# A change to a kernel

A Trainium2 kernel in raw Bass. Each change is traced through the code before it is run; then its result is given, and at the end why.

## The inputs

The reference program's inputs, by name, type and shape:

~~~text
x: float32 [8, 128, 128]
ctx_768: float32 [8, 128, 96]
L0_xattn_Wv: float32 [64, 128]
L0_xattn_bv: float32 [64]
L0_xattn_Wt: float32 [64, 96]
L0_xattn_bt: float32 [64]
L0_ffn_w_gate: float32 [384, 128]
L0_ffn_w_up: float32 [384, 128]
L0_ffn_w_down: float32 [128, 384]
L1_xattn_Wq: float32 [128, 1024]
L1_xattn_Wk: float32 [96, 1024]
L1_xattn_Wv: float32 [96, 1024]
L1_xattn_Wout: float32 [1024, 128]
L1_xattn_bout: float32 [128]
L1_ffn_gate_w: float32 [128, 8]
L1_ffn_gate_b: float32 [8]
L1_ffn_w1: float32 [8, 128, 512]
L1_ffn_b1: float32 [8, 512]
L1_ffn_w2: float32 [8, 512, 128]
L1_ffn_b2: float32 [8, 128]
~~~

## The kernel

This version passes the check below. Parts that the changes do not touch are left out, as marked.

~~~python
import concourse.bass as bass
from concourse import mybir
from contextlib import ExitStack
def xattn_ffn_two_layers(nc, x, ctx_768, L0_xattn_Wv, L0_xattn_bv, L0_xattn_Wt, L0_xattn_bt, L0_ffn_w_gate,
                         L0_ffn_w_up, L0_ffn_w_down, L1_xattn_Wq, L1_xattn_Wk, L1_xattn_Wv, L1_xattn_Wout,
                         L1_xattn_bout, L1_ffn_gate_w, L1_ffn_gate_b, L1_ffn_w1, L1_ffn_b1, L1_ffn_w2,
                         L1_ffn_b2, out):
    fp32, fp32r, u32 = mybir.dt.float32, mybir.dt.float32r, mybir.dt.uint32
    ALU, ACT, AX = mybir.AluOpType, mybir.ActivationFunctionType, mybir.AxisListType
    P = 128
    NB, S, D = x.shape
    C = ctx_768.shape[2]
    T = NB * S
    HALF = T // 2
# ... lines 15 to 18 left out
    NBLK = D // BLK
    NH = L1_xattn_Wq.shape[1] // P
    DH = P
    NE, _, F1 = L1_ffn_w1.shape
    FC1 = F1 // P
    assert S == P and D == P and T == 1024 and NH % 2 == 0 and NE % 2 == 0
# ... lines 25 to 36 left out
    with es:
        def sb(name, shape, dt=fp32):
            return es.enter_context(nc.sbuf_tensor(name, shape, dt))
# ... lines 40 to 43 left out
        ones = sb("ones", [P, P])
# ... lines 45 to 47 left out
        xs = sb("xs", [P, NB, D])
        xn = sb("xn", [P, NB, D])
        xnT = sb("xnT", [P, T])
# ... lines 51 to 63 left out
        wv0 = sb("wv0", [HD, D])
# ... lines 65 to 77 left out
        bout = sb("bout", [1, D])
        A_hi = sb("A_hi", [D, NH + 1, C], fp32r)
        A_lo = sb("A_lo", [D, NH + 1, C], fp32r)
        BW = D + 1
        Bh = sb("Bh", [C + 1, NH, BW])
        Acur_hi = sb("Acur_hi", [D, 2, C], fp32r)
        Acur_lo = sb("Acur_lo", [D, 2, C], fp32r)
        qT_hi = sb("qT_hi", [C + 1, 2, T], fp32r)
        qT_lo = sb("qT_lo", [C, 2, T], fp32r)
        tmax = sb("tmax", [P, NB])
        Z = sb("Z", [P, C + CH], fp32r)
        rsum = sb("rsum", [P, 2, CH])
        O = sb("O", [C + 1, 2, HALF])
        P_hi = sb("P_hi", [P, NB, HALF], fp32r)
# ... lines 92 to 98 stand in the diff
        w1 = sb("w1", [D, NE, F1])
        w2 = sb("w2", [P, NE, FC1, D])
        w1_hi = sb("w1_hi", [D, 2, F1], fp32r)
        w1_lo = sb("w1_lo", [D, 2, F1], fp32r)
        w2_hi = sb("w2_hi", [P, 2, FC1 * D], fp32r)
        w2_lo = sb("w2_lo", [P, 2, FC1 * D], fp32r)
        b2 = sb("b2", [NE, D])
        logit = sb("logit", [P, NB, NE])
        top = sb("top", [P, NB, 8])
        topi = sb("topi", [P, NB, 8], u32)
        topf = sb("topf", [P, NB, 8])
        iota_i = sb("iota_i", [P, NE], mybir.dt.int32)
# ... lines 111 to 118 left out
        gate_rows = R[:, 4 * T:6 * T].rearrange("p (a t) -> p a t", a=2)
        moeT = R[:, 6 * T:7 * T]
        term = R[:, 7 * T:8 * T]
        wq = w1[:, 0:2, :].rearrange("p a f -> p (a f)")
        wout = w1[:, 2:4, :].rearrange("p a f -> p (a f)").rearrange("p (h d) -> p h d", h=NH)
        wk, wv = R[0:C, 0:NH * DH], R[0:C, NH * DH:2 * NH * DH]
        vT, vsq, tT, tsq = (R[0:HD, (2 + i) * T:(3 + i) * T] for i in range(4))
        cosr = R[:, 6 * T:7 * T].rearrange("p (b d) -> p b d", b=NB)
        A32 = R[:, 7 * T:7 * T + NH * C].rearrange("p (h c) -> p h c", h=NH)
        hT = R[:, 8 * T:8 * T + 2 * (D + 2 * C)].rearrange("p (a c) -> p a c", a=2)
# ... lines 129 to 132 left out
        ps = es.enter_context(nc.psum_tensor("ps", [P, 8, HALF], fp32))
        def chunks(bank, n=CH):
            return ps[:, bank, 0:n * P].rearrange("p (b d) -> p b d", b=n)
        ld = {n: sem("ld_" + n) for n in ("x0", "x1", "ctx", "w0", "wf", "watt", "wout", "small", "w1", "w2")}
# ... lines 137 to 139 left out
        xT_ps, xT_ready, xT_hi_ready, xT_lo_ready = sem("xT_ps"), sem("xT_ready"), sem("xT_hi_ready"), sem("xT_lo_ready")
# ... lines 141 to 156 left out
        y_ps, rs_ready, y_added = sem("y_ps"), sem("rs_ready"), sem("y_added")
        bout_ps, bout_added = sem("bout_ps"), sem("bout_added")
        b1T_ps, b1T_ready, logit_ps, logit_read = sem("b1T_ps"), sem("b1T_ready"), sem("logit_ps"), sem("logit_read")
        dtop_ready, etop_ready, gates_ready, gT_ps, gT_ready, b2_ps = (
            sem("dtop_ready"), sem("etop_ready"), sem("gates_ready"), sem("gT_ps"), sem("gT_ready"), sem("b2_ps"))
# ... lines 162 to 170 left out
        ey_ps, term_ready, moe_init, moe_added = sem("ey_ps"), sem("term_ready"), sem("moe_init"), sem("moe_added")
# ... lines 172 to 184 left out
        NT = 2 * FC1
        HID_HI_DVE = (0, 2, 4, 6)
        HID_LO_POOL = (1, 5)
        HID_LO_DVE = tuple(s for s in range(NT) if s not in HID_LO_POOL)
        assert NT == NB
        def hid_split(e, s):
            if s in HID_LO_POOL:
                return hid_lo_pool, len(HID_LO_POOL) * e + HID_LO_POOL.index(s) + 1
            return hid_lo_dve, len(HID_LO_DVE) * e + HID_LO_DVE.index(s) + 1
        @block.sync
        def _(sp):
            def load(dst, src, s):
                sp.dma_start(dst, src).then_inc(s, 16)
            for h in range(2):
                load(xs[:, h * CH:(h + 1) * CH, :], x[h * CH:(h + 1) * CH].rearrange("b s d -> s b d"), ld[f"x{h}"])
            load(wt0[:, :], L0_xattn_Wt, ld["w0"])
            load(wv0[:, :], L0_xattn_Wv, ld["w0"])
            load(bt0[:, :], L0_xattn_bt.rearrange("(h o) -> h o", o=1), ld["w0"])
            load(bv0[:, :], L0_xattn_bv.rearrange("(h o) -> h o", o=1), ld["w0"])
            for i, w in enumerate((L0_ffn_w_gate, L0_ffn_w_up)):
                load(wf[:, i, :, :].rearrange("p (c n) k -> p c (n k)", c=FC0),
                     w.rearrange("(c p) d -> p c d", p=P), ld["wf"])
            load(wf[:, 2, :, :].rearrange("p n k -> p (n k)"), L0_ffn_w_down, ld["wf"])
# ... lines 208 to 214 stand in the diff
                load(w2[:, e, :, :], L1_ffn_w2[e].rearrange("(c p) d -> p c d", p=P), ld["w2"])
            sp.wait_ge(AB_ready, NH)
            load(w1[:, :, :], L1_ffn_w1.rearrange("e d f -> d e f"), ld["w1"])
            sp.wait_ge(gT_ready, 1)
            sp.dma_start(gates_dram[:, :], gatesT).then_inc(gates_stored, 16)
            sp.wait_ge(gates_stored, 16)
            for e in range(NE):
                if e >= 2:
                    sp.wait_ge(term_ready, 2 * (e - 1))
                sp.dma_start(gate_rows[:, e % 2, :], gates_dram[e:e + 1, :].to_broadcast([P, T])
                             ).then_inc(gate_row[e % 2], 16)
# ... lines 226 to 231 left out
        def _(pool):
            nc.gpsimd.memset(ident[:, :], 0.0)
            nc.gpsimd.memset(ones[:, :], 1.0)
# ... lines 235 to 240 left out
            nc.gpsimd.memset(A_hi[:, NH, :].bitcast(fp32), 0.0)
            nc.gpsimd.memset(A_lo[:, NH, :].bitcast(fp32), 0.0)
# ... lines 243 to 246 left out
            def rstd_pow(k):
                b = slice(0, NB) if k < 2 else slice((k % 2) * CH, (k % 2 + 1) * CH)
# ... lines 249 to 258 left out
            pool.wait_ge(ld["ctx"], 16)
# ... lines 260 to 264 left out
            pool.wait_ge(AB_ready, NH)
            nc.gpsimd.tensor_tensor(out=A_lo[:, 0:NH, :], in0=A32, in1=A_hi[:, 0:NH, :].bitcast(fp32),
# ... lines 267 to 276 left out
            pool.wait_ge(ld["w1"], 16)
            pool.wait_ge(ld["w2"], 16 * NE)
            w2_first = w2[:, 0:2, :, :].rearrange("p e c d -> p e (c d)")
            nc.gpsimd.tensor_copy(b1cur[:, :, :].rearrange("p a c -> p (a c)"), b1T[:, 0:2 * FC1])
# ... lines 281 to 306 left out
            with pool.Fori(0, NH // 2 - 1) as i:
                head(2 * i + 1, 1)
                head(2 * i + 2, 0)
            head(NH - 1, 1, stage=False)
            rstd_pow(4)
            rstd_pow(5)
            def hidden_lo(e, s):
                if s in HID_HI_DVE:
                    pool.wait_ge(hid_hi_dve, len(HID_HI_DVE) * e + HID_HI_DVE.index(s) + 1)
                else:
                    pool.wait_ge(hid_ready, NT * e + s + 1)
                nc.gpsimd.tensor_tensor(out=P_lo[:, s, :], in0=E[:, s, :], in1=P_hi[:, s, :].bitcast(fp32),
                                        op=ALU.subtract).then_inc(hid_lo_pool, 1)
# ... lines 320 to 328 left out
            def add_term(e, hf, first=False):
                pool.wait_ge(term_ready, 2 * e + hf + 1)
                if first:
                    pool.wait_ge(moe_init, hf + 1)
                else:
                    pool.wait_ge(moe_added, 2 * e + hf - 1)
                c = slice(hf * HALF, (hf + 1) * HALF)
                nc.gpsimd.tensor_tensor(out=moeT[:, c], in0=term[:, c], in1=moeT[:, c], op=ALU.add
                                        ).then_inc(moe_added, 1)
            def expert(e, buf, last=False):
                if not last:
                    w1_low(e + 1, 1 - buf)
                for s in range(NT):
                    if s in HID_LO_POOL:
                        hidden_lo(e, s)
                    if s == 0:
                        add_term(e - 1, 0)
                    if s == FC1:
                        add_term(e - 1, 1)
                        if not last:
                            w2_low(e + 1, 1 - buf)
            hidden_lo(0, HID_LO_POOL[0])
            pool.wait_ge(dtop_ready, 1)
            nc.gpsimd.tensor_tensor(out=etop[:, :], in0=base_e[:, :], in1=dtop[:, :], op=ALU.pow
                                    ).then_inc(etop_ready, 1)
# ... lines 354 to 361 stand in the diff
                expert(2 * i + 2, 0)
                expert(2 * i + 3, 1)
            expert(NE - 2, 0)
            expert(NE - 1, 1, last=True)
            add_term(NE - 1, 0)
            add_term(NE - 1, 1)
        @block.tensor
        def _(pe):
            mm, tr = nc.tensor.matmul, nc.tensor.transpose
            def transpose_half(k, h, bank):
                for j in range(CH):
# ... lines 373 to 376 left out
            pe.wait_ge(ld["ctx"], 16)
# ... lines 378 to 381 left out
            pe.wait_ge(ld["w0"], 64)
            tr(ps[0:C, 2, 0:HD], wt0[:, :], ident[0:HD, 0:HD])
            tr(ps[0:D, 2, HD:2 * HD], wv0[:, :], ident[0:HD, 0:HD]).then_inc(wT0_ps, 1)
            pe.wait_ge(wT0_ready, 1)
            for h in range(2):
                pe.wait_ge(ctxT_ready, h + 1)
                mm(ps[0:HD, 3 + h, :], wT0[0:C, 0, :], ctxT[:, h * HALF:(h + 1) * HALF], start=True, stop=True
# ... lines 389 to 391 left out
            def squared_norms(i, sq, bank):
                for b in range(NB):
                    j = mm(ps[:, bank, b:b + 1], sq[:, b * P:(b + 1) * P], ones[0:HD, 0:1],
# ... lines 395 to 397 left out
            for h in range(2):
                pe.wait_ge(xT_ready, h + 1)
                mm(ps[0:HD, 3 + h, :], wT0[:, 1, :], xnT[:, h * HALF:(h + 1) * HALF], start=True, stop=True
# ... lines 401 to 404 left out
            for b in range(NB):
                i = mm(ps[:, 5 + b // CH, (b % CH) * P:(b % CH + 1) * P], vT[:, b * P:(b + 1) * P],
# ... lines 407 to 411 left out
            for b in range(NB):
                i = mm(ps[:, b // CH, (b % CH) * P:(b % CH + 1) * P], rn[:, 0, b:b + 1].to_broadcast([P, P]),
# ... lines 414 to 416 left out
            pe.wait_ge(ld["watt"], 48)
            pe.wait_ge(ld["wout"], 16)
            def head_transposes(h):
# ... lines 420 to 422 left out
                cols = slice(h * DH, (h + 1) * DH)
                tr(ps[:, bank, 0:D], wq[:, cols], ident[:, :])
                tr(ps[:, bank, D:D + C], wk[:, cols], ident[0:C, 0:C])
                tr(ps[:, bank, D + C:D + 2 * C], wv[:, cols], ident[0:C, 0:C]).then_inc(hT_ps, 1)
            def head_products(h):
# ... lines 428 to 433 left out
                mm(ps[:, bank, 0:C], w[:, 0:D], w[:, D:D + C], start=True, stop=True)
                mm(ps[0:C, bank, P:P + D], w[:, D + C:D + 2 * C], wout[:, h, :], start=True, stop=True
                   ).then_inc(AB_ps, 1)
            head_transposes(0)
            for h in range(NH):
                if h + 1 < NH:
# ... lines 440 to 442 left out
            pe.wait_ge(AB_ready, NH)
# ... lines 444 to 449 left out
            pe.wait_ge(ld["small"], 80)
            tr(ps[:, 7, 0:NE * FC1], b1n[:, :], ident[0:NE * FC1, 0:NE * FC1]).then_inc(b1T_ps, 1)
            pe.wait_ge(b1T_ready, 1)
            def spread_max(k):
                pe.wait_ge(am_ready, k + 1)
                mm(ps[:, 7, 0:P], amax[:, k, 3:4].to_broadcast([P, P]), ident[:, :], start=True, stop=True
# ... lines 456 to 464 left out
            for j in range(4 * FC0):
                w, c, h = j // (2 * FC0), j // 2 % FC0, j % 2
                if j < 2:
                    pe.wait_ge(xT_ready, 2 + h + 1)
# ... lines 469 to 473 left out
                mm(ps[:, j % 5, :], wfT[:, w * FC0 + c, :], xnT[:, h * HALF:(h + 1) * HALF], start=True, stop=True
# ... lines 475 to 479 left out
            for b in range(NB):
                if b % CH == 0:
                    pe.wait_ge(no_ready, b // CH + 1)
                for c in range(FC0):
                    i = mm(ps[:, 5 + b // CH, (b % CH) * P:(b % CH + 1) * P], sig[:, c, b * P:(b + 1) * P],
# ... lines 485 to 488 left out
            mm(ps[:, 4, 0:D], ones[0:1, :], bout[:, :], start=True, stop=True).then_inc(bout_ps, 1)
            def project(head, f, hb):
                if f == 0:
                    pe.wait_ge(Acur_ready, head + 1)
                cols = slice(f * HALF, (f + 1) * HALF)
                o = ps[0:C, 6, :]
                mm(o, Acur_hi[:, hb, :], xnT_hi[:, cols], start=True, stop=False)
                mm(o, Acur_hi[:, hb, :], xnT_lo[:, cols], start=False, stop=False)
                mm(o, Acur_lo[:, hb, :], xnT_hi[:, cols], start=False, stop=True).then_inc(q_ps, 1)
            def max_tile(u, f, hb, n, first=False):
# ... lines 499 to 506 left out
                mm(ps[:, FIRST_MAX_BANKS[n % 4] if first else 2 + n % 2, :], qT_hi[0:C, hb, q0:q0 + P], ctxT_hi[0:C, kh * HALF:(kh + 1) * HALF],
                   start=True, stop=True).then_inc(max_ps, 1)
            def max_row(u):
                pe.wait_ge(z_ready, u + 1)
                for qc in range(CH):
                    i = mm(ps[0:C + 1, 7, qc * P:(qc + 1) * P], Z[:, qc:qc + C + 1], ident_r[:, :], start=True,
                           stop=True)
                i.then_inc(z_ps, 1)
            def score_tile(u, f, hb, t, first=False):
# ... lines 516 to 520 left out
                k, q, o = slice(t * P, (t + 1) * P), slice(f * HALF, (f + 1) * HALF), ps[:, t % 2, :]
                mm(o, ctxT_hi[:, k], qT_hi[:, hb, q], start=True, stop=False)
                mm(o, ctxT_hi[0:C, k], qT_lo[:, hb, q], start=False, stop=False)
                mm(o, ctxT_lo[:, k], qT_hi[0:C, hb, q], start=False, stop=True).then_inc(st_ps, 1)
            def output_chunk(u, f, t):
# ... lines 526 to 530 left out
                mm(o, ctx_hi[:, t, :], P_hi[:, t, :], start=(t == 0), stop=False)
                mm(o, ctx_lo[:, t, :], P_hi[:, t, :], start=False, stop=False)
                mm(o, ctx_hi[:, t, :], P_lo[:, t, :], start=False, stop=(t == NB - 1)).then_inc(pv_ps, 1)
            def y_place(f, j):
                return ps[:, 4 + f, j * BW:(j + 1) * BW] if j < CH - 1 else ps[:, 6, 0:BW]
            def project_out(u, head, f):
                pe.wait_ge(o_ready, u + 1)
                for j in range(CH):
                    i = mm(y_place(f, j), O[:, f, j * P:(j + 1) * P], Bh[:, bass.ds(head, 1), :].rearrange("p o d -> p (o d)"),
                           start=True, stop=True)
                i.then_inc(y_ps, 1)
            def unit(u, head, f, hb, first=False, second=False, n_next=2):
                n_max = 0
                for t in range(NB):
                    score_tile(u, f, hb, t, first)
                    if t == 0 and n_next == 2:
                        pe.wait_ge(q_lo_ready, u + 2)
                        if not (first or second):
                            pe.wait_ge(y_added, u - 1)
# ... lines 550 to 552 left out
                    if t == LAG and not (first or second):
                        pe.wait_ge(y_added, u - 1)
                    for k in range(2):
                        if n_next >= 1 and k < MAX_AT[t]:
# ... lines 557 to 562 left out
                    if n_next >= 1 and t == Z_AT:
                        max_row(u + 1)
                    if t == Y_AT and not first:
                        if n_next == 2:
# ... lines 567 to 570 left out
            pe.wait_ge(xT_lo_ready, 1)
# ... lines 572 to 576 left out
            pe.wait_ge(xT_lo_ready, 2)
# ... lines 578 to 581 left out
            unit(0, 0, 0, 0, first=True)
            unit(1, 0, 1, 0, second=True)
            with pe.Fori(0, NH // 2 - 1) as i:
                for k in range(4):
                    unit(4 * i + 2 + k, 2 * i + 1 + k // 2, k % 2, (k // 2 + 1) % 2)
            unit(2 * NH - 2, NH - 1, 0, 1, n_next=1)
            unit(2 * NH - 1, NH - 1, 1, 1, n_next=0)
            for t in range(NB - LAG, NB):
                output_chunk(2 * NH - 1, 1, t)
            transpose_half(3, 0, 7)
            project_out(2 * NH - 1, NH - 1, 1)
            def router():
# ... lines 594 to 602 stand in the diff
                for b in range(NB):
                    i = tr(ps[0:NE, 6 + b // CH, (b % CH) * P:(b % CH + 1) * P], gates[:, b, :], ident[:, :])
                i.then_inc(gT_ps, 1)
            def gate_bias():
                pe.wait_ge(gT_ready, 1)
                for h in range(2):
                    mm(ps[:, 6 + h, :], b2[:, :], gatesT[:, h * HALF:(h + 1) * HALF], start=True, stop=True
                       ).then_inc(b2_ps, 1)
            def hidden_tile(e, buf, s, first=False, second=False):
                hf, c = s // FC1, s % FC1
                if s == 0:
                    if first:
                        pe.wait_ge(w_split, 2)
                    elif not second:
                        pe.wait_ge(w1_lo_ready, e - 1)
                if not (first and s < 4):
                    pe.wait_ge(hid_ready, 2 * FC1 * e + s - 3)
                f, t = slice(c * P, (c + 1) * P), slice(hf * HALF, (hf + 1) * HALF)
                o = ps[:, s % 4, :]
                mm(o, w1_hi[:, buf, f], xnT_hi[:, t], start=True, stop=False)
                mm(o, w1_hi[:, buf, f], xnT_lo[:, t], start=False, stop=False)
                mm(o, w1_lo[:, buf, f], xnT_hi[:, t], start=False, stop=True).then_inc(hid_ps, 1)
            def output_tile(e, buf, s, first=False, second=False):
                hf, c = s // FC1, s % FC1
# ... lines 627 to 648 stand in the diff
            for s in range(FC1):
                hidden_tile(0, 0, s, first=True)
            transpose_half(3, 1, 6)
# ... lines 652 to 666 stand in the diff
            for h in range(2):
                pe.wait_ge(moe_added, 2 * (NE - 1) + h + 1)
                for j in range(CH):
                    i = tr(ps[:, h, j * P:(j + 1) * P], moeT[:, (h * CH + j) * P:(h * CH + j + 1) * P], ident[:, :])
                i.then_inc(moe_ps, 1)
        @block.scalar
        def _(act):
            af, count = nc.scalar.activation, [0]
            def link(ins):
                count[0] += 1
                ins.then_inc(act_done, 1)
                act.wait_ge(act_done, count[0])
            act.dma_start(ctx[:, :, :], ctx_768.rearrange("b s c -> s b c")).then_inc(ld["ctx"], 16)
            act.dma_start(wq[:, :], L1_xattn_Wq).then_inc(ld["watt"], 16)
            act.dma_start(wk, L1_xattn_Wk).then_inc(ld["watt"], 16)
            act.dma_start(wv, L1_xattn_Wv).then_inc(ld["watt"], 16)
            def cols(h):
                return slice(h * HALF, (h + 1) * HALF)
            act.wait_ge(const_ready, 1)
            af(ident_r[:, :], ident[:, :], ACT.Copy).then_inc(ident_r_ready, 1)
            for h in range(2):
                act.wait_ge(ctxT_ps, h + 1)
                af(ctxT[:, cols(h)], ps[0:C, h, :], ACT.Copy)
                af(ctxT_hi[0:C, cols(h)], ps[0:C, h, :], ACT.Copy).then_inc(ctxT_ready, 1)
# ... lines 691 to 693 left out
            def with_bias(src_ps, bias, dst, dst_sq, ready):
                for h in range(2):
                    act.wait_ge(src_ps, h + 1)
                    af(dst[:, cols(h)], ps[0:HD, 3 + h, :], ACT.Identity, bias=bias[:, 0:1])
                    af(dst_sq[:, cols(h)], ps[0:HD, 3 + h, :], ACT.Square, bias=bias[:, 0:1]).then_inc(ready, 1)
            def evacuate_xT(k, bank, plain=True):
                for h in range(2):
                    act.wait_ge(xT_ps, 2 * k + h + 1)
                    af(xnT[:, cols(h)], ps[:, bank + h, :], ACT.Copy).then_inc(xT_ready, 1)
# ... lines 703 to 705 left out
            def keep_products(h):
# ... lines 707 to 710 left out
                af(Bh[0:C, h, 0:D], ps[0:C, bank, P:P + D], ACT.Copy).then_inc(AB_ready, 1)
            for h in range(NH):
# ... lines 713 to 715 left out
                af(hT[:, h % 2, :], ps[:, 3 + h % 2, 0:D + 2 * C], ACT.Copy).then_inc(hT_ready, 1)
                if h >= 1:
                    keep_products(h - 1)
            keep_products(NH - 1)
# ... lines 720 to 723 left out
            af(b1T[:, :], ps[:, 7, 0:NE * FC1], ACT.Copy).then_inc(b1T_ready, 1)
            evacuate_xT(1, 5)
            for j in range(4 * FC0):
                act.wait_ge(raw_ps, j + 1)
                dst = (g_raw, u_raw)[j // (2 * FC0)]
                af(dst[:, j // 2 % FC0, cols(j % 2)], ps[:, j % 5, :], ACT.Copy).then_inc(raw_ready, 1)
# ... lines 730 to 733 left out
                act.wait_ge(ng_ready, c + 1)
                af(sig[:, c, :], g_raw[:, c, :], ACT.Sigmoid, scale=qs[:, 1, 0:1]).then_inc(sig_ready, 1)
            act.wait_ge(inv_ready, 1)
            for c in range(FC0):
                first_quant_step(2, u_raw[:, c, :])
            act.wait_ge(inv_ready, 2)
            for c in range(1, FC0):
                first_quant_step(3, sig[:, c, :])
            act.wait_ge(inv_ready, 3)
            first_quant_step(4, sig[:, :, cols(1)])
            def split_xT(k, h, bank):
# ... lines 745 to 750 stand in the diff
            def queries_hi(u, f, hb):
                act.wait_ge(q_ps, u + 1)
                af(qT_hi[0:C, hb, cols(f)], ps[0:C, 6, :], ACT.Copy).then_inc(q_hi_ready, 1)
            def max_row(u, f, hb):
                act.wait_ge(z_ps, u + 1)
                af(qT_hi[C:C + 1, hb, cols(f)], ps[C:C + 1, 7, :], ACT.Copy).then_inc(mrow_ready, 1)
            def take_output(u, f):
                act.wait_ge(pv_ps, NB * (u + 1))
                af(O[:, f, :], ps[0:CW, 4 + f, :], ACT.Copy).then_inc(o_ready, 1)
            def unit(u, f, hb, first=False, n_next=2):
                for t in range(NB):
# ... lines 762 to 768 left out
                    if t == 1 and n_next == 2:
# ... lines 770 to 772 left out
                    if t == Z_AT and n_next >= 1:
                        max_row(u + 1, 1 - f, hb if f == 0 else 1 - hb)
            queries_hi(0, 0, 0)
            split_xT(2, 1, 1)
# ... lines 777 to 780 left out
            with act.Fori(0, NH // 2 - 1) as i:
                for k in range(4):
                    unit(4 * i + 2 + k, k % 2, (k // 2 + 1) % 2)
            unit(2 * NH - 2, 0, 1, n_next=1)
            unit(2 * NH - 1, 1, 1, n_next=0)
            nc.scalar.preload_act_table(ACT.Gelu)
            take_output(2 * NH - 1, 1)
            split_xT(3, 0, 7)
            def hidden(e, buf, s, first=False):
                act.wait_ge(hid_ps, NT * e + s + 1)
                if not first:
                    act.wait_ge(ey_ps, NT * (e - 1) + s + 1)
                bias = b1cur[:, buf, s % FC1:s % FC1 + 1]
                i = af(E[:, s, :], ps[:, s % 4, :], ACT.Gelu, bias=bias)
                if s not in HID_HI_DVE:
                    i = af(P_hi[:, s, :], ps[:, s % 4, :], ACT.Gelu, bias=bias)
                i.then_inc(hid_ready, 1)
            for s in range(FC1):
                hidden(0, 0, s, first=True)
            split_xT(3, 1, 6)
            for s in range(FC1, NT):
                hidden(0, 0, s, first=True)
            for s in range(FC1):
                hidden(1, 1, s)
            act.wait_ge(gT_ps, 1)
# ... lines 806 to 815 stand in the diff
                    for s in range(NT):
                        hidden(2 * i + 2 + buf, buf, s)
        @block.vector
        def _(dve):
            v, count = nc.vector, [0]
            def link(ins):
                count[0] += 1
                ins.then_inc(dve_done, 1)
                dve.wait_ge(dve_done, count[0])
            def cols(h):
                return slice(h * HALF, (h + 1) * HALF)
            def chunk_stats(h):
                for b in range(h * CH, (h + 1) * CH):
                    i = v.bn_stats(bstat[:, b, :], xs[:, b, :])
                return i
            def layer_norm_stats(h=None):
                b0, b1 = (0, NB) if h is None else (h * CH, (h + 1) * CH)
                for b in range(b0, b1):
                    i = v.bn_aggr(mv[:, b, :], bstat[:, b, :])
                link(i)
                v.tensor_scalar(var_eps[:, b0:b1], mv[:, b0:b1, 1], LN_EPS, None, ALU.add).then_inc(var_ready, 1)
            def half(t, h):
                return t[:, h * CH:(h + 1) * CH, :]
            def layer_norm(k, h=None):
                dve.wait_ge(rstd_ready, k + 1 if h is None else 2 * k + h - 1)
                for b in range(NB) if h is None else range(h * CH, (h + 1) * CH):
                    i = v.tensor_scalar(xn[:, b, :], xs[:, b, :], mv[:, b, 0:1], rstd[:, b:b + 1], ALU.subtract,
                                        ALU.mult)
                    i.then_inc(xn_ready, 1)
            v.memset(ctxT_hi[C:C + 1, :].bitcast(fp32), 1.0)
            v.memset(Bh[0:C, :, D:BW], 0.0)
            v.memset(Bh[C:C + 1, :, 0:D], 0.0)
            v.memset(Bh[C:C + 1, :, D:BW], 1.0)
            for h in range(2):
                dve.wait_ge(ld[f"x{h}"], 16)
                i = chunk_stats(h)
            link(i)
            layer_norm_stats()
            layer_norm(0)
            for h in range(2):
                dve.wait_ge(ctxT_ready, h + 1)
                v.tensor_tensor(ctxT_lo[:, cols(h)], ps[0:C, h, :], ctxT_hi[0:C, cols(h)].bitcast(fp32),
                                ALU.subtract).then_inc(ctxT_lo_ready, 1)
            dve.wait_ge(ld["wf"], 48)
            w3 = wf[:, :, :, :].rearrange("p a n k -> p (a n) k")
            link(v.tensor_reduce(wf_s[:, :], w3, AX.X, ALU.max, apply_absolute_value=True))
            link(v.tensor_scalar(wf_s[:, :], wf_s[:, :], 1.0 / WMAX, SCALE_MIN, ALU.mult, ALU.max))
            link(v.reciprocal(wf_rs[:, :], wf_s[:, :]))
            def per_block(t):
                return t[:, :].rearrange("p (n o) -> p n o", o=1).to_broadcast([P, NWB, BLK])
            link(v.tensor_tensor(w3, w3, per_block(wf_rs), ALU.mult))
            link(v.tensor_scalar(w3, w3, WMAX, -WMAX - 1.0, ALU.min, ALU.max))
            link(v.tensor_scalar(w3, w3, MAGIC, MAGIC, ALU.add, ALU.subtract))
            v.tensor_tensor(w3, w3, per_block(wf_s), ALU.mult).then_inc(wq_ready, 1)
# ... lines 870 to 880 left out
            for h in range(2):
                dve.wait_ge(rt_ps, h + 1)
                for j in range(CH):
                    b = h * CH + j
                    i = v.tensor_scalar(cosr[:, b, :], chunks(h)[:, j, :], rn[:, 1, b:b + 1], 1.0 / COS_EPS,
                                        ALU.mult, ALU.min)
            link(i)
            for h in range(2):
                dve.wait_ge(dots_ps, h + 1)
                i = v.tensor_tensor(half(cosr, h), chunks(5 + h), half(cosr, h), ALU.mult)
            i.then_inc(x_added, 1)
            dve.wait_ge(x_added, 1)
            for h in range(2):
                link(v.tensor_tensor(half(xs, h), half(xs, h), half(cosr, h), ALU.add))
                i = chunk_stats(h)
# ... lines 896 to 899 left out
            def quant_scale(k, unit):
                s_q = 1.0 / QMAX if unit is None else qs[:, k, 2:3]
                link(v.tensor_scalar(qs[:, k, 0:1], qs[:, k, 7:8], s_q, SCALE_MIN, ALU.mult, ALU.max))
# ... lines 903 to 905 left out
                return v.tensor_scalar(qs[:, k, 1:2], qs[:, k, 3:4], unit, None, ALU.mult)
            def unit_over_qmax(k, unit):
                return v.tensor_scalar(qs[:, k, 2:3], unit, 1.0 / QMAX, None, ALU.mult)
            def first_quant_step(k, t):
                return v.tensor_scalar(t, t, qs[:, k, 1:2], MAGIC, ALU.mult, ALU.add)
# ... lines 911 to 916 left out
            layer_norm_stats()
# ... lines 918 to 946 left out
            def times_sigmoid(c):
                dve.wait_ge(sig_ready, c + 1)
                link(v.tensor_scalar(sig[:, c, :], sig[:, c, :], SIG_TOP, MAGIC16, ALU.min, ALU.add))
                link(v.scalar_tensor_tensor(out=sig[:, c, :], in0=sig[:, c, :], scalar=MAGIC16, in1=g_raw[:, c, :],
                                            op0=ALU.subtract, op1=ALU.mult))
# ... lines 952 to 967 left out
            for c in range(FC0):
                if c >= 1:
                    dve.wait_ge(vq_ready, FC0 + c)
                link(v.scalar_tensor_tensor(out=sig[:, c, :], in0=sig[:, c, :], scalar=MAGIC, in1=u_raw[:, c, :],
                                            op0=ALU.subtract, op1=ALU.mult))
# ... lines 973 to 976 left out
            link(v.tensor_scalar(so_unit, qs[:, 3, 0:1], su, None, ALU.mult))
            unit_over_qmax(4, so_unit)
            global_max(4)
            quant_scale(4, so_unit).then_inc(inv_ready, 1)
            dve.wait_ge(inv_ready, 3)
            link(first_quant_step(4, sig[:, :, cols(0)]))
            second_quant_step(sig[:, :, cols(0)]).then_inc(no_ready, 1)
            dve.wait_ge(vq_ready, 2 * FC0)
            second_quant_step(sig[:, :, cols(1)]).then_inc(no_ready, 1)
            def add_down(h):
                dve.wait_ge(down_ps, h + 1)
                return v.scalar_tensor_tensor(out=half(xs, h), in0=chunks(5 + h), scalar=qs[:, 4, 0:1],
# ... lines 989 to 996 stand in the diff
            link(chunk_stats(0))
            layer_norm_stats(0)
            add_down(1).then_inc(x_added, 2)
            layer_norm(2, 0)
            dve.wait_ge(x_added, 3)
            link(chunk_stats(1))
            layer_norm_stats(1)
            split_xT(2, 0, 0)
            layer_norm(2, 1)
            def queries_lo(u, f, hb):
                dve.wait_ge(q_hi_ready, u + 1)
                v.tensor_tensor(qT_lo[:, hb, cols(f)], ps[0:C, 6, :], qT_hi[0:C, hb, cols(f)].bitcast(fp32),
# ... lines 1009 to 1027 left out
            def add_head(u, f):
# ... lines 1029 to 1031 left out
                v.reciprocal(rsum[:, f, 0:CH - 1], y[:, :, D])
                v.reciprocal(rsum[:, f, CH - 1:CH], y_last[:, D:BW]).then_inc(rs_ready, 1)
                dve.wait_ge(rs_ready, u + 1)
                for j in range(CH):
                    b = f * CH + j
                    i = v.scalar_tensor_tensor(out=xs[:, b, :], in0=y[:, j, 0:D] if j < CH - 1 else y_last[:, 0:D],
                                               scalar=rsum[:, f, j:j + 1], in1=xs[:, b, :], op0=ALU.mult, op1=ALU.add)
                i.then_inc(y_added, 1)
            def unit(u, f, hb, first=False, n_next=2):
                n_max = 0
                for t in range(NB):
                    for k in range(2):
                        if n_next >= 1 and k < MAX_AT[t]:
                            tile_max(u + 1, n_max)
                            n_max += 1
                            if n_max == 2 * CH:
                                join_tiles(u + 1)
                        if k == 0:
                            split_exp(u, t)
                    if t == 1 and n_next == 2:
# ... lines 1052 to 1061 stand in the diff
                tile_max(0, n, first=True)
            join_tiles(0, first=True)
            queries_lo(1, 1, 0)
            dve.wait_ge(bout_ps, 1)
            v.tensor_tensor(xs[:, :, :], xs[:, :, :],
                            ps[:, 4, 0:D].rearrange("p (o d) -> p o d", o=1).to_broadcast([P, NB, D]), ALU.add
                            ).then_inc(bout_added, 1)
            unit(0, 0, 0, first=True)
            dve.wait_ge(bout_added, 1)
            unit(1, 1, 0)
            with dve.Fori(0, NH // 2 - 1) as i:
                for k in range(4):
# ... lines 1074 to 1085 stand in the diff
                if s in HID_HI_DVE:
                    v.tensor_copy(P_hi[:, s, :], E[:, s, :]).then_inc(hid_hi_dve, 1)
                    dve.wait_ge(hid_hi_dve, len(HID_HI_DVE) * e + HID_HI_DVE.index(s) + 1)
                if s in HID_LO_DVE:
                    v.tensor_tensor(P_lo[:, s, :], E[:, s, :], P_hi[:, s, :].bitcast(fp32), ALU.subtract
                                    ).then_inc(hid_lo_dve, 1)
            for s in range(2):
                split_hidden(0, s)
            split_xT(3, 1, 6)
# ... lines 1095 to 1101 stand in the diff
            for b in range(NB):
                i = v.max_index(topi[:, b, :], top[:, b, :], logit[:, b, :])
            v.tensor_tensor(dtop[:, :], top[:, :, 1], top[:, :, 0], ALU.subtract).then_inc(dtop_ready, 1)
            link(v.tensor_copy(iota_f[:, :], iota_i[:, :]))
            link(v.tensor_copy(topf[:, :, :], topi[:, :, :]))
            for s in range(FC1, FC1 + 2):
                split_hidden(0, s)
            dve.wait_ge(etop_ready, 1)
            link(v.tensor_scalar(g01[:, 1, :], etop[:, :], 1.0, None, ALU.add))
            link(v.reciprocal(g01[:, 0, :], g01[:, 1, :]))
            link(v.tensor_tensor(g01[:, 1, :], etop[:, :], g01[:, 0, :], ALU.mult))
            def along_e(a):
                return a.rearrange("p (b o) -> p b o", o=1).to_broadcast([P, NB, NE])
            iota_b = iota_f[:, :].rearrange("p (o e) -> p o e", o=1).to_broadcast([P, NB, NE])
            for j, g in ((0, gate_a), (1, gate_b)):
                link(v.tensor_tensor(g[:, :, :], iota_b, topf[:, :, j:j + 1].to_broadcast([P, NB, NE]), ALU.is_equal))
                link(v.tensor_tensor(g[:, :, :], g[:, :, :], along_e(g01[:, j, :]), ALU.mult))
            v.tensor_tensor(gates[:, :, :], gate_a[:, :, :], gate_b[:, :, :], ALU.add).then_inc(gates_ready, 1)
            for s in range(FC1 + 2, NT):
                split_hidden(0, s)
            def weigh(e, buf, hf, k, first=False):
                dve.wait_ge(ey_ps, NT * e + FC1 * (hf + 1))
                if hf == 0:
# ... lines 1125 to 1131 stand in the diff
                v.tensor_copy(b1cur[:, buf, :], b1T[:, bass.ds(FC1 * e, FC1)])
                v.tensor_copy(w1_hi[:, buf, :], w1[:, bass.ds(e, 1), :].rearrange("p o f -> p (o f)")
                              ).then_inc(w1_hi_ready, 1)
            def w2_high(e, buf):
                dve.wait_ge(ey_ps, NT * (e - 1))
                v.tensor_copy(w2_hi[:, buf, :], w2[:, bass.ds(e, 1), :, :].rearrange("p o c d -> p (o c d)")
                              ).then_inc(w2_hi_ready, 1)
            def expert(e, buf, k, last=False):
                if not last:
                    w1_high(e + 1, 1 - buf)
                for s in range(NT):
                    split_hidden(e, s)
                    if s == 0:
                        weigh(e - 1, 1 - buf, 0, k + buf)
                    if s == FC1:
                        weigh(e - 1, 1 - buf, 1, None)
                        if not last:
                            w2_high(e + 1, 1 - buf)
# ... lines 1150 to 1159 stand in the diff
                expert(2 * i + 3, 1, i + 1)
# ... lines 1161 to 1167 stand in the diff
_INS = ['x', 'ctx_768', 'L0_xattn_Wv', 'L0_xattn_bv', 'L0_xattn_Wt', 'L0_xattn_bt', 'L0_ffn_w_gate', 'L0_ffn_w_up',
        'L0_ffn_w_down', 'L1_xattn_Wq', 'L1_xattn_Wk', 'L1_xattn_Wv', 'L1_xattn_Wout', 'L1_xattn_bout',
        'L1_ffn_gate_w', 'L1_ffn_gate_b', 'L1_ffn_w1', 'L1_ffn_b1', 'L1_ffn_w2', 'L1_ffn_b2']
_OUTS = [((8, 128, 128), 'float32')]
def kernel(**inputs):
    import numpy as _np
    import concourse.bacc as _bacc
    from concourse import mybir as _mybir
    from concourse.bass_utils import run_bass_kernel_spmd as _run
    nc = _bacc.Bacc("TRN2", target_bir_lowering=False, num_devices=1)
    arrays, args = {}, []
# ... lines 1179 to 1189 left out
~~~

## The check

Each version is built for the chip and then run in the instruction-level simulator with its race detector on. The run must end, and the outputs must be finite and agree with the reference within bounds. A version can fail by a data race, a semaphore race, a deadlock, NaN or inf, wrong values, a read of memory that it has not written, or a refusal by the build. The simulator fills memory that was never written with NaN and refuses most reads of bytes that still belong to an earlier tile. The race detector takes semaphore waits and drains, with what follows from them, as order. Queue order serves between TensorE's matmuls and transposes, except in the row-tile case below; on another engine it does not order a compute instruction's write after an earlier compute instruction's read, whatever the distance. It also counts as data races, when nothing orders them, two engines on one PSUM bank and 32-partition quadrant, reads included; two matmuls from different row tiles of one tiling mode into one bank and quadrant; and two Pool instructions in which different Q7 cores both read or both write the same 16 partitions, the cores being counted from each operand's start partition. A wait on an engine's compute instruction covers its earlier compute instructions. Most reads of SBUF or PSUM bytes last written under another tensor's name are refused, padding included.

## Change 1, to the kernel above

~~~diff
--- before.py
+++ after.py
@@ -92,7 +92,7 @@
         P_lo = sb("P_lo", [P, NB, HALF], fp32r)
         R = sb("R", [P, 9 * T])
         gw = sb("gw", [D, NE])
-        gb = sb("gb", [1, NE])
+        gb = sb("gb", [P, NE])
         b1n = sb("b1n", [NE * FC1, P])
         b1T = sb("b1T", [P, NE * FC1])
         b1cur = sb("b1cur", [P, 2, FC1])
@@ -208,7 +208,7 @@
             load(wout[:, :, :], L1_xattn_Wout.rearrange("(h j) d -> j h d", j=DH), ld["wout"])
             load(bout[:, :], L1_xattn_bout.rearrange("(o d) -> o d", o=1), ld["small"])
             load(gw[:, :], L1_ffn_gate_w, ld["small"])
-            load(gb[:, :], L1_ffn_gate_b.rearrange("(o d) -> o d", o=1), ld["small"])
+            load(gb[:, :], L1_ffn_gate_b.rearrange("(o d) -> o d", o=1).to_broadcast([P, NE]), ld["small"])
             load(b1n[:, :], L1_ffn_b1.rearrange("e (c p) -> (e c) p", p=P), ld["small"])
             load(b2[:, :], L1_ffn_b2, ld["small"])
             for e in range(NE):
@@ -354,8 +354,8 @@
             hidden_lo(0, HID_LO_POOL[1])
             hidden_lo(1, HID_LO_POOL[0])
             w1_low(2, 0)
+            hidden_lo(1, HID_LO_POOL[1])
             add_term(0, 0, first=True)
-            hidden_lo(1, HID_LO_POOL[1])
             add_term(0, 1, first=True)
             w2_low(2, 0)
             with pool.Fori(0, NE // 2 - 2) as i:
@@ -594,9 +594,7 @@
                 pe.wait_ge(xT_ready, 6)
                 pe.wait_ge(xT_lo_ready, 3)
                 for b in range(NB):
-                    o = ps[:, 7, b * NE:(b + 1) * NE]
-                    mm(o, xnT[:, b * P:(b + 1) * P], gw[:, :], start=True, stop=False)
-                    i = mm(o, ones[0:1, :], gb[:, :], start=False, stop=True)
+                    i = mm(ps[:, 7, b * NE:(b + 1) * NE], xnT[:, b * P:(b + 1) * P], gw[:, :], start=True, stop=True)
                 i.then_inc(logit_ps, 1)
             def transpose_gates():
                 pe.wait_ge(gates_ready, 1)
@@ -627,22 +625,21 @@
                 pe.wait_ge(*hid_split(e, s))
                 if s == 0 and not (first or second):
                     pe.wait_ge(w2_lo_ready, e - 1)
-                if c == 0 and not first:
-                    pe.wait_ge(term_ready, 2 * (e - 1) + hf + 1)
-                o, w = ps[:, 4 + hf, :], slice(c * D, (c + 1) * D)
+                if c == 0 and not (first or second):
+                    pe.wait_ge(term_ready, 2 * (e - 2) + hf + 1)
+                if c == 0 and second:
+                    pe.wait_ge(moe_init, hf + 1)
+                o, w = ps[:, 4 + 2 * buf + hf, :], slice(c * D, (c + 1) * D)
                 mm(o, w2_hi[:, buf, w], P_hi[:, s, :], start=(c == 0), stop=False)
                 mm(o, w2_lo[:, buf, w], P_hi[:, s, :], start=False, stop=False)
                 mm(o, w2_hi[:, buf, w], P_lo[:, s, :], start=False, stop=(c == FC1 - 1)).then_inc(ey_ps, 1)
-            def expert(e, buf, second=False):
-                for s in range(NT):
-                    hidden_tile(e, buf, s, second=second)
-                    if s < FC1:
-                        output_tile(e - 1, 1 - buf, s + FC1, first=second)
-                    else:
-                        output_tile(e, buf, s - FC1, second=second)
-                    if second and s == FC1 - 1:
-                        transpose_gates()
-                        gate_bias()
+            def outputs(e, buf):
+                for s in range(FC1):
+                    hidden_tile(e, buf, s + FC1)
+                    output_tile(e, buf, s)
+                for s in range(FC1):
+                    hidden_tile(e + 1, 1 - buf, s)
+                    output_tile(e, buf, s + FC1)
             pe.wait_ge(xT_lo_ready, 3)
             pe.wait_ge(exp_ready, 2 * NH * NB)
             pe.wait_ge(max_read, 2 * NH * 2 * CH)
@@ -652,15 +649,33 @@
             output_tile(0, 0, 0, first=True)
             output_tile(0, 0, 1, first=True)
             router()
-            output_tile(0, 0, 2, first=True)
-            output_tile(0, 0, 3, first=True)
             pe.wait_ge(xT_lo_ready, 4)
             for s in range(FC1, NT):
                 hidden_tile(0, 0, s, first=True)
-            expert(1, 1, second=True)
-            with pe.Fori(0, NE // 2 - 1) as i:
-                expert(2 * i + 2, 0)
-                expert(2 * i + 3, 1)
+                if s % 2 == 1:
+                    output_tile(0, 0, 2 + s // 2 - FC1 // 2, first=True)
+            for s in range(FC1):
+                hidden_tile(1, 1, s, second=True)
+                output_tile(0, 0, s + FC1, first=True)
+            transpose_gates()
+            hidden_tile(1, 1, FC1, second=True)
+            hidden_tile(1, 1, FC1 + 1, second=True)
+            gate_bias()
+            for s in range(FC1 + 2, NT):
+                hidden_tile(1, 1, s, second=True)
+                output_tile(1, 1, s - FC1 - 2, second=True)
+            output_tile(1, 1, FC1 - 2, second=True)
+            output_tile(1, 1, FC1 - 1, second=True)
+            for s in range(FC1):
+                hidden_tile(2, 0, s)
+                output_tile(1, 1, s + FC1, second=True)
+            with pe.Fori(0, NE // 2 - 2) as i:
+                outputs(2 * i + 2, 0)
+                outputs(2 * i + 3, 1)
+            outputs(NE - 2, 0)
+            for s in range(FC1):
+                hidden_tile(NE - 1, 1, s + FC1)
+                output_tile(NE - 1, 1, s)
             for s in range(FC1, NT):
                 output_tile(NE - 1, 1, s)
             pe.wait_ge(hid_ready, NT * NE)
@@ -745,6 +760,8 @@
                 act.wait_ge(xT_ps, 2 * k + h + 1)
                 af(xnT_hi[:, cols(h)], ps[:, bank, :], ACT.Copy).then_inc(xT_hi_ready, 1)
                 if k == 3:
+                    if h == 0:
+                        act.wait_ge(xT_lo_ready, 3)
                     af(xnT[:, cols(h)], ps[:, bank, :], ACT.Copy).then_inc(xT_ready, 1)
             nc.scalar.preload_act_table(ACT.Exp)
             split_xT(2, 0, 0)
@@ -806,10 +823,12 @@
             for h in range(2):
                 j = af(gatesT[:, cols(h)], ps[0:NE, 6 + h, :], ACT.Copy)
             j.then_inc(gT_ready, 1)
+            hidden(1, 1, FC1)
+            hidden(1, 1, FC1 + 1)
             for h in range(2):
                 act.wait_ge(b2_ps, h + 1)
                 af(moeT[:, cols(h)], ps[:, 6 + h, :], ACT.Copy).then_inc(moe_init, 1)
-            for s in range(FC1, NT):
+            for s in range(FC1 + 2, NT):
                 hidden(1, 1, s)
             with act.Fori(0, NE // 2 - 1) as i:
                 for buf in range(2):
@@ -989,8 +1008,8 @@
                                               in1=half(xs, h), op0=ALU.mult, op1=ALU.add)
             def split_xT(k, h, bank):
                 dve.wait_ge(xT_hi_ready, 2 * (k - 2) + h + 1)
-                if k == 3:
-                    dve.wait_ge(xT_ready, 4 + h + 1)
+                if k == 3 and h == 1:
+                    dve.wait_ge(xT_ready, 6)
                 v.tensor_tensor(xnT_lo[:, cols(h)], ps[:, bank, :], xnT_hi[:, cols(h)].bitcast(fp32),
                                 ALU.subtract).then_inc(xT_lo_ready, 1)
             link(add_down(0))
@@ -1052,10 +1071,6 @@
                         queries_lo(u + 2, f, 1 - hb)
                     if t == Y_AT + 1 and not first:
                         add_head(u - 1, 1 - f)
-                        if n_next == 0:
-                            dve.wait_ge(y_added, u)
-                            link(chunk_stats(0))
-                            layer_norm_stats(0)
             queries_lo(0, 0, 0)
             split_xT(2, 1, 1)
             for n in range(2 * CH):
@@ -1074,12 +1089,15 @@
                     unit(4 * i + 2 + k, k % 2, (k // 2 + 1) % 2)
             unit(2 * NH - 2, 0, 1, n_next=1)
             unit(2 * NH - 1, 1, 1, n_next=0)
+            dve.wait_ge(y_added, 2 * NH - 1)
+            link(chunk_stats(0))
+            layer_norm_stats(0)
             layer_norm(3, 0)
+            split_xT(3, 0, 7)
             add_head(2 * NH - 1, 1)
             dve.wait_ge(y_added, 2 * NH)
             link(chunk_stats(1))
             layer_norm_stats(1)
-            split_xT(3, 0, 7)
             layer_norm(3, 1)
             def split_hidden(e, s):
                 dve.wait_ge(hid_ready, NT * e + s + 1)
@@ -1095,7 +1113,8 @@
             for s in range(2, FC1):
                 split_hidden(0, s)
             dve.wait_ge(logit_ps, 1)
-            link(v.tensor_copy(logit[:, :, :].rearrange("p b e -> p (b e)"), ps[:, 7, 0:NB * NE]))
+            link(v.tensor_tensor(logit[:, :, :], ps[:, 7, 0:NB * NE].rearrange("p (b e) -> p b e", e=NE),
+                                 gb[:, :].rearrange("p (o e) -> p o e", o=1).to_broadcast([P, NB, NE]), ALU.add))
             for b in range(NB):
                 i = v.max(top[:, b, :], logit[:, b, :])
             link(i)
@@ -1125,7 +1144,7 @@
                     dve.wait_ge(gate_row[buf], 16 * k)
                 if not first:
                     dve.wait_ge(moe_added, 2 * (e - 1) + hf + 1)
-                v.tensor_tensor(term[:, cols(hf)], ps[:, 4 + hf, :], gate_rows[:, buf, cols(hf)], ALU.mult
+                v.tensor_tensor(term[:, cols(hf)], ps[:, 4 + 2 * buf + hf, :], gate_rows[:, buf, cols(hf)], ALU.mult
                                 ).then_inc(term_ready, 1)
             def w1_high(e, buf):
                 dve.wait_ge(hid_ready, NT * (e - 1))
@@ -1150,10 +1169,10 @@
             w1_high(2, 0)
             for s in range(FC1 + 1):
                 split_hidden(1, s)
-            weigh(0, 0, 0, 1, first=True)
             for s in range(FC1 + 1, NT):
                 split_hidden(1, s)
-            weigh(0, 0, 1, 1, first=True)
+            weigh(0, 0, 0, 1, first=True)
+            weigh(0, 0, 1, None, first=True)
             w2_high(2, 0)
             with dve.Fori(0, NE // 2 - 2) as i:
                 expert(2 * i + 2, 0, i + 1)
@@ -1161,7 +1180,7 @@
             expert(NE - 2, 0, NE // 2 - 1)
             expert(NE - 1, 1, NE // 2 - 1, last=True)
             weigh(NE - 1, 1, 0, NE // 2)
-            weigh(NE - 1, 1, 1, NE // 2)
+            weigh(NE - 1, 1, 1, None)
             for h in range(2):
                 dve.wait_ge(moe_ps, h + 1)
                 v.tensor_tensor(half(xs, h), chunks(h), half(xs, h), ALU.add).then_inc(out_ready, 1)
~~~

### Trace

1. Hunks in order.
- `gb` grows from `[1, NE]` to `[P, NE]`, and its load broadcasts the DRAM row (semaphore `ld["small"]`).
- Pool: `hidden_lo(1, HID_LO_POOL[1])` moves ahead of `add_term(0, 0, first=True)`.
- PE `router`: the bias matmul goes, leaving one matmul per b in bank 7.
- PE `output_tile`: bank becomes `4 + 2 * buf + hf`, with waits on `term_ready` two experts back or on `moe_init`. `expert` becomes `outputs`.
- PE tail order: hidden and output tiles, `transpose_gates` and `gate_bias` are reordered. The loop runs `NE // 2 - 2` trips.
- Act: `split_xT(3, 0, 7)` waits for `xT_lo_ready` 3 before its second copy. `hidden(1, 1, 4)` and `(1, 1, 5)` move before the `moeT` copies.
- DVE `split_xT`: the `xT_ready` wait remains only for h == 1.
- DVE: half 0 statistics move out of the last unit, and `split_xT(3, 0, 7)` moves before the last `add_head`.
- DVE: logits become a PSUM plus `gb` add, `weigh` reads the new bank, both `weigh(0, ...)` follow all expert 1 splits, and k is None for hf 1.

2. Constants. T = 1024 and S = 128 give NB = 8 and HALF = 512. `chunks` puts CH = 4 chunks in one bank. `assert NT == NB` gives FC1 = 4. Banks 0-3 hold hidden tiles, 4/5 even experts' outputs, 6/7 odd experts' outputs.

3. `gb`. Does DVE read it before the DMA lands? PE executes `pe.wait_ge(ld["small"], 80)`: bout, gw, gb, b1n and b2 are five loads, 80. The router's `logit_ps` increment comes later on PE, and DVE has `dve.wait_ge(logit_ps, 1)`. The order is transitive. All 128 partitions are written, since the source is broadcast. The add takes one PSUM input and one SBUF input, which meets the Trainium skill's PSUM page rule of at most one PSUM tensor input for VectorE. Shapes are `[P, NB, NE]` on all three operands. Each router region now has one `start=True` matmul and no later accumulation, so clearing bits over the bank harms no open sum. The extra `gb` rows cost no allocator space, because a one-partition tensor already reserves its bytes everywhere.

4. xT for k = 3, h = 0. Can Act and DVE read bank 7 together, or wait in a circle? Act waits xT_ps 7, copies `xnT_hi` (xT_hi_ready 3), then waits `xT_lo_ready` 3. DVE waits `xT_hi_ready` 2*1+0+1 = 3, reads bank 7 and increments `xT_lo_ready` from 2 to 3. Act then reads again and makes xT_ready 5. The two reads alternate with a semaphore each way, and there is no circle. For h = 1, Act performs both copies (xT_ready 6) and DVE waits for 6. Closed.

5. DVE's earlier split. PE issues `transpose_half(3, 0, 7)` before `project_out(2 * NH - 1, ...)`, so DVE may split before `add_head(2NH-1, 1)`. The statistics wait `y_added` 2NH-1, which is the count after `add_head(2NH-2, 0)`, performed in the last unit. Pool reaches `rstd_pow(4)` after `head(NH - 1, ...)`, whose work supports that same unit. No circle shows.
What did `xT_lo_ready` 3 formerly imply that it no longer does? It implied the last `add_head` was done, whose reads are banks 5 and 6. The next PE writes are hidden tiles to banks 0-3, guarded by `exp_ready` and `max_read`. Bank 6 is next written by `transpose_half(3, 1, 6)`, which consumes `layer_norm(3, 1)`, and that stands after `dve.wait_ge(y_added, 2 * NH)`. Its wait line is left out, but neither that order nor that function changed. Bank 5 is next written by `output_tile(0, 0, 4)`, which waits on DVE's split of slot 4. The overwritten `P_hi` and `P_lo` were consumed by `output_chunk`, and `E` by the DVE and Pool splits that it waits for, before Act's `hid_ps` wait could be met. Half 0 of `xnT_lo` is overwritten only after xT_hi_ready 3, itself after xT_ps 7, which follows PE's old projections.

6. PE start of the experts. hidden(0,0..3), the transpose, output(0,0), output(0,1), router. Then s = 4: hidden; s = 5: hidden, output index 2+2-2 = 2; s = 7: hidden, output index 2+3-2 = 3. Then hidden(1,s) with output(0,s+4), s = 0..3. All eight outputs of expert 0 appear once, in order. Router bank 7 was last read under xT_ready 5 and xT_lo_ready 3, both covered by its waits for 6 and 3.
output(0,2) and output(0,3) need DVE splits made before the logit wait. output(0,4..7) need splits around the gates, and Pool's hidden_lo(0,5) after etop. Those depend on `logit_ps`, already issued, and on hidden(0,4..7), which Act reaches without a gate wait.

7. Gates and bias. `transpose_gates` writes banks 6 and 7 after `gates_ready`, hence after the logit read, and xT_lo_ready 4 covers bank 6. Act has run hidden(1,0..3), needing ey_ps 1..4, before it waits `gT_ps`. PE then issues hidden(1,4) waiting hid_ready 9 and hidden(1,5) waiting 10, both met by hidden(1,0) and hidden(1,1). `gate_bias` waits `gT_ready`. Act's moved hidden(1,4) and hidden(1,5) need hid_ps 13 and 14 and ey_ps 5 and 6, all issued earlier. Then b2_ps 1 and 2 give moe_init 1 and 2.

8. Expert 1 outputs in banks 6 and 7. Is the bias read before the bank is overwritten? output(1,0) uses 4+2*1+0 = 6 and waits moe_init 1. output(1,4) uses 7 and waits moe_init 2. Closed. hidden(1,6) waits hid_ready 11 and hidden(1,7) waits 12, given by Act's hidden(1,2) and (1,3), before the moe copies. Outputs 1,0 and 1,1 in the loop, then 2 and 3, then 4..7 beside hidden(2,0..3): complete.

9. Steady state. output(2,0) waits term_ready 1 for bank 4 and output(2,4) waits 2 for bank 5: those are weigh(0,0) and weigh(0,1). output(3,0) waits 3 for bank 6, weigh(1,0). In general 2(e-2)+hf+1 is exactly the count left by weigh(e-2,hf). DVE's bank uses the same buf: weigh(0,0,..), weigh(e-1,1-buf,..), weigh(NE-1,1,..). All match.
Hidden banks: hidden(e,s) waits 8e+s-3, the count after the tile four earlier in the same bank.

10. Circles in a middle expert e. PE order is hidden(e,0..3) with output(e-1,4..7), then hidden(e,4..7) with output(e,0..3). Act hidden(e,4) needs ey_ps 8(e-1)+5, issued before it. DVE split(e,4) precedes weigh(e-1,1), whose ey_ps 8e is already issued. Pool's add_term(e-1,1) and w2_low(e+1) need only that. hidden(e+1,0) needs w1_lo_ready e, made at Pool's start of expert e, and hid_ready 8e+5. No wait looks ahead. `w1_high(e+1)` waits hid_ready 8e, after expert e-1's last use of the buffer. `w2_high(e+1)` waits ey_ps 8e, likewise.

11. Expert 1 on DVE and Pool. Pool: hidden_lo(0,5), hidden_lo(1,1), w1_low(2,0), hidden_lo(1,5) waiting hid_ready 14, which precedes moe_init on Act. Then add_term waits term_ready 1 and moe_init 1. DVE weighs after split(1,7), and hidden(1,7) needs ey_ps 8 only. w2_low(2,0) comes later but PE's output(2,0) merely waits for w2_lo_ready 1. Pool's semaphore counts stay 1,2,3,4. The None k is used only under `if hf == 0`, so it is never multiplied.

12. Ends. The loop's last trip is i = NE/2-3: outputs(NE-4) and outputs(NE-3), with hidden(NE-2,0..3). outputs(NE-2) adds hidden(NE-1,0..3), and the tail gives hidden(NE-1,4..7) and the last eight outputs. The final transposes use banks 0 and 1 after `hid_ready` NT*NE. Gate-row reuse still waits term_ready 2(e-1), both halves of weigh(e-2).

13. Weighing. No fault was found. The riskiest new access is output(1,0) writing bank 6 where Act reads the bias; `pe.wait_ge(moe_init, hf + 1)` closes it. Next is the shared bank 7 in split_xT, closed by `act.wait_ge(xT_lo_ready, 3)`. The remaining risk sits in lines left out. The forecast is a pass.

Verdict before the run: it passes the check (chance of passing: 88 in 100).

### Result

The version passed the check.

## Why change 1 passed

A near version failed with a data race:

~~~text
PsumBankConflict: PSUM bank conflict (core 0): PE WRITE(ps) and the earlier Activation READ(ps) both use PSUM bank 7, partitions 0-31, and nothing orders them: the earlier instruction is Activation instruction #351 and engine PE is only synchronized with Activation instructions through #350.
Prior Instruction I-2758 : ACT Activation wait:S[b2_ps]>=2 out=[dt.float32@R_set+6656:[[9216, 128], [1, 512]]] in=[dt.float32@ps_set+3584:[[4096, 128], [1, 512]], 0, 1, 0] func=ActivationFunctionType.Copy  update:S[moe_init]++1
[cut]
~~~

From that version to this one:

~~~diff
--- before.py
+++ after.py
@@ -634,11 +634,11 @@
                 mm(o, w2_lo[:, buf, w], P_hi[:, s, :], start=False, stop=False)
                 mm(o, w2_hi[:, buf, w], P_lo[:, s, :], start=False, stop=(c == FC1 - 1)).then_inc(ey_ps, 1)
-            def expert(e, buf):
-                for s in range(NT):
-                    hidden_tile(e, buf, s)
-                    if s < FC1:
-                        output_tile(e - 1, 1 - buf, s + FC1)
-                    else:
-                        output_tile(e, buf, s - FC1)
+            def outputs(e, buf):
+                for s in range(FC1):
+                    hidden_tile(e, buf, s + FC1)
+                    output_tile(e, buf, s)
+                for s in range(FC1):
+                    hidden_tile(e + 1, 1 - buf, s)
+                    output_tile(e, buf, s + FC1)
             pe.wait_ge(xT_lo_ready, 3)
             pe.wait_ge(exp_ready, 2 * NH * NB)
@@ -667,7 +667,14 @@
             output_tile(1, 1, FC1 - 2, second=True)
             output_tile(1, 1, FC1 - 1, second=True)
-            with pe.Fori(0, NE // 2 - 1) as i:
-                expert(2 * i + 2, 0)
-                expert(2 * i + 3, 1)
+            for s in range(FC1):
+                hidden_tile(2, 0, s)
+                output_tile(1, 1, s + FC1, second=True)
+            with pe.Fori(0, NE // 2 - 2) as i:
+                outputs(2 * i + 2, 0)
+                outputs(2 * i + 3, 1)
+            outputs(NE - 2, 0)
+            for s in range(FC1):
+                hidden_tile(NE - 1, 1, s + FC1)
+                output_tile(NE - 1, 1, s)
             for s in range(FC1, NT):
                 output_tile(NE - 1, 1, s)
~~~

The tightest place is bank 7. Expert 1's outputs with hf = 1 go to `ps[:, 4 + 2 * buf + hf, :]`, 4 + 2 + 1 = 7, where Activation still reads the bias product into `moeT`. The line that protects it is `pe.wait_ge(moe_init, hf + 1)` under `if c == 0 and second:`. It is reached because `output_tile(1, 1, s + FC1, second=True)` is peeled out of the loop.

The near version issued that tile inside the loop, as `output_tile(e - 1, 1 - buf, s + FC1)` with e = 2 and no flag. It then waited `term_ready` 2 * (1 - 2) + 1 + 1 = 0, which is nothing. `hidden_tile(2, 0, 0)` waits hid_ready 13, and the split of slot 4 rests on 13 as well. Activation raises 13 with `hidden(1, 1, FC1)`, ahead of the `moeT` copies.

The message names the reader: the copy with `wait:S[b2_ps]>=2`, bank 7, raising `moe_init`, instruction #351. PE is ordered only through #350, likely the half 0 copy that `moe_init` 1 covers. The PE writer is cut off; it is likely the first matmul of output (1, 4). The rule is the check's own, with the same bank and quadrant rule on the Trainium skill's PSUM page.

On a chip. No chip run of this version is shown, and a pass in the simulator leaves that open.

The trace in hindsight. The forecast was right, decided by step 8: output (1, 0) waits moe_init 1 and output (1, 4) waits 2. The near run confirms that the second wait is needed. Step 8 did not show that hid_ready fails to cover the read.

Step 11 is false in "hidden(1,7) needs ey_ps 8 only": `act.wait_ge(hid_ps, NT * e + s + 1)` also asks for hid_ps 16. PE issues that tile before output (1, 1), so no circle follows.

Step 5 rested on left-out lines for the wait before `transpose_half(3, 1, 6)`, for `rstd_pow` and for PE's order in the last units. The pass settles those doubts for the simulator.

To carry over. When a software-pipelined loop is shifted and a first-use wait hangs on a flag such as `second`, evaluate the wait for every tile of that expert, including those issued from the next expert's body. A general formula that gives 0 leaves the bank's previous reader on another engine unordered, unless another wait covers it.
